# A change to a kernel

A Trainium2 kernel in raw Bass. Each change is traced through the code before it is run; then its result is given, and at the end why.

## The inputs

From the reference program:

~~~python
kernel_name = 'mk_gnn_preln_d1_gnn_r8_3d1fe4'
_drawn_inputs = setup_inputs
def setup_inputs(seed: int=0):
    np.random.seed(seed)
    _w = jnp.asarray
    def _rec_inputs():
        import jax
        import jax.numpy as jnp
        _gk = jax.random.key(seed)
        x = -0.0002117 + 1 * jax.random.normal(jax.random.fold_in(_gk, 1), (12500, 256), jnp.float32)
        src = jax.random.randint(jax.random.fold_in(_gk, 2), (200000,), 0, 12500, jnp.int32)
        dst = jax.random.randint(jax.random.fold_in(_gk, 3), (200000,), 0, 12500, jnp.int32)
        _o = jnp.argsort(dst, stable=True)
        src = src[_o]
        dst = dst[_o]
        return (x, src, dst)
    x, src, dst = _rec_inputs()
    def _L0_gnn_setup():
        import jax, jax.numpy as jnp
        import numpy as np
        N = 12500
        D = 256
        E = 37500
        BN_EPS = 1e-05
        def _batchnorm(x, gamma, beta):
            mean = jnp.mean(x, axis=0)
            var = jnp.var(x, axis=0)
            return (x - mean) * jax.lax.rsqrt(var + BN_EPS) * gamma + beta
        key = jax.random.key(seed)
        ks = jax.random.split(key, 8)
        h = jax.random.normal(ks[0], (N, D), dtype=jnp.float32)
        edge_index = jax.random.randint(ks[1], (2, E), 0, N, dtype=jnp.int64)
        W1 = jax.random.normal(ks[2], (D, 2 * D), dtype=jnp.float32) / np.sqrt(D)
        b1 = jnp.zeros((2 * D,), dtype=jnp.float32)
        g1 = jnp.ones((2 * D,), dtype=jnp.float32)
        bt1 = jnp.zeros((2 * D,), dtype=jnp.float32)
        W2 = jax.random.normal(ks[3], (2 * D, D), dtype=jnp.float32) / np.sqrt(2 * D)
        b2 = jnp.zeros((D,), dtype=jnp.float32)
        g2 = jnp.ones((D,), dtype=jnp.float32)
        bt2 = jnp.zeros((D,), dtype=jnp.float32)
        eps_gin = jnp.zeros((), dtype=jnp.float32)
        return {'h': h, 'edge_index': edge_index, 'W1': W1, 'b1': b1, 'g1': g1, 'bt1': bt1, 'W2': W2, 'b2': b2, 'g2': g2, 'bt2': bt2, 'eps_gin': eps_gin}
    _L0_gnn_all = _L0_gnn_setup()
    _L0_gnn_in = {k: v for k, v in _L0_gnn_all.items() if k in ('W1', 'b1', 'g1', 'bt1', 'W2', 'b2', 'g2', 'bt2', 'eps_gin')}
    del _L0_gnn_all
    return {'x': x, 'src': src, 'dst': dst, 'L0_gnn_W1': _L0_gnn_in['W1'], 'L0_gnn_b1': _L0_gnn_in['b1'], 'L0_gnn_g1': _L0_gnn_in['g1'], 'L0_gnn_bt1': _L0_gnn_in['bt1'], 'L0_gnn_W2': _L0_gnn_in['W2'], 'L0_gnn_b2': _L0_gnn_in['b2'], 'L0_gnn_g2': _L0_gnn_in['g2'], 'L0_gnn_bt2': _L0_gnn_in['bt2'], 'L0_gnn_eps_gin': _L0_gnn_in['eps_gin']}
def setup_inputs(seed=0):
    import zlib
    import numpy as np
    out = dict(_drawn_inputs(seed))
    spreads = {'L0_gnn_b1': (0.0, 0.8),
     'L0_gnn_g1': (1.0, 0.2),
     'L0_gnn_bt1': (0.0, 0.302),
     'L0_gnn_b2': (0.0, 0.8),
     'L0_gnn_g2': (1.0, 0.2),
     'L0_gnn_bt2': (0.0, 0.1)}
    factors = {}
    for name, (base, spread) in spreads.items():
        noise = np.random.default_rng([zlib.crc32(name.encode()), seed]).standard_normal(out[name].shape)
        drawn = base * np.exp(spread * noise) if base else spread * noise
        out[name] = jnp.asarray(drawn.astype(out[name].dtype))
    for name, factor in factors.items():
        out[name] = (out[name] * factor).astype(out[name].dtype)
    return out
~~~

## The kernel

This version passes the check below. Parts that the changes do not touch are left out, as marked.

~~~python
import concourse.bass as bass
from concourse import mybir
from contextlib import ExitStack
P = 128
D = 256
F = 512
DB, FB = D // P, F // P
GT = 8
PG = 2
SLOTS = GT * PG
RG = 4
W = 96
HALF = (W - 1) / 2
LN_EPS = BN_EPS = 1e-5
BANK = 512
Q = 4
QN = Q * P
TB = 3
XU = 8
XW = Q * D
X_FIRST = 4
X_EARLY = 16
SP_QUARTERS = 11
ACT_QUARTERS = 5
H_FROM = 30
H_NODES = 14
HB = 4
ROW_BUFS = 3
PIECE = 16
ROW_BYTES = 4 * D
def ceil(a, b):
    return -(-a // b)
def build(nc, x, src, dst, W1, b1, g1, bt1, W2, b2, g2, bt2, eps_gin, out):
    f32, i32 = mybir.dt.float32, mybir.dt.int32
    ALU = mybir.AluOpType
    ACT = mybir.ActivationFunctionType
    X = mybir.AxisListType.X
    N, E = x.shape[0], src.shape[0]
    NI = ceil(E, P * SLOTS)
    NT = ceil(N, P)
    assert NI == NT and NI >= 4 and N % 4 == 0 and NI * PG <= BANK
    LASTN = N - P * (NT - 1)
    NG, NE = NI * PG, NI * SLOTS
    TILES = ceil(E, P)
    assert ceil(TILES, GT) == NG
    EB = ceil(NE, P)
    FULLB = E // (P * P)
    RROWS = E // P - FULLB * P
    REDGE = E % P
    NZ = NT * P + W
    GW = max(w for w in range(1, BANK + 1) if N % w == 0)
    NW = N // GW
    NQF, NQ = N // QN, ceil(N, QN)
    TAILN = N - NQF * QN
    assert NT % Q == 2 and TAILN == P + LASTN
    ctx = ExitStack()
    with ctx:
        def sb(name, shape, dt=f32):
            return ctx.enter_context(nc.sbuf_tensor(name, shape, dt))
        def sem(name):
            return ctx.enter_context(nc.semaphore(name))
        at_dram = nc.dram_tensor("row_at", (EB, P, P), i32, kind="Internal").ap()
        x_bytes = x.rearrange("n d -> (n d)").bitcast(mybir.dt.uint8)
        h_dram = nc.dram_tensor("h_rows", (N, D), f32, kind="Internal").ap()
        h_bytes = h_dram.rearrange("n d -> (n d)").bitcast(mybir.dt.uint8)
        H_ACT = H_FROM - 1
        def quarters(q, n):
            return q * n // 4
# ... lines 69 to 75 left out
        SP_X = len(sp_groups)
# ... lines 77 to 87 left out
        t_dram = nc.dram_tensor("t_T", (NQ, P, FB, QN), f32, kind="Internal").ap()
# ... lines 89 to 91 left out
        WORK = 7 * XW
        ONCE = [n_early, n_w1, n_sel, n_tb, n_zt, D]
        MAIN = [WORK, sum(ONCE), 2 * EB * P + NE, 3 * GT * D]
        AHEAD2 = NQF - 1
        U_AT = X_EARLY * XW
        X_AFTER_T = (WORK + sum(ONCE[:3])) // XW
        TIN_AT = sum(MAIN[:3]) + GT * D
# ... lines 99 to 136 left out
        ident = sb("ident", [P, P])
# ... lines 138 to 182 left out
        ps = ctx.enter_context(nc.psum_tensor("ps", [P, 8, BANK], f32))
        win_ps = [ps[0:W, b, 0:D] for b in (0, 1)]
        winT_ps = ps[:, 2, 0:DB * W].rearrange("p (f w) -> p f w", w=W)
        hT_ps, hT_last = (a.rearrange("p (f n) -> p f n", n=P) for a in (ps[:, 3, 0:D], ps[:, 7, P:P + D]))
        t_ps = [ps[:, 4 + b, :] for b in range(TB)]
        tr_ps = [[ps[:, 2 + b, :] for b in (0, 1)], [ps[:, 4 + b, :] for b in (0, 1)]]
        misc_ps = ps[:, 6, :]
        base_ps = ps[:, 1, 0:NG]
        zero_ps = ps[:, 0, :].rearrange("p (f n) -> p f n", f=DB)
        prm_ps = ps[:, 5, P:P + 18]
        iota_ps = ps[:, 7, 0:W]
        flag_ps = ps[0:1, 5, 0:P]
        g_ps = ps[:, 0:2, :]
        c_ps = [[ps[:, 2 * b + f, :] for f in range(DB)] for b in (0, 1)]
        o_ps = [ps[:, 4 + 2 * b:6 + 2 * b, :] for b in (0, 1)]
        s_ident, s_iota, s_pad, s_zero, s_w = (sem(n) for n in ("s_ident", "s_iota", "s_pad", "s_zero", "s_w"))
        s_apart = sem("s_apart")
        s_first, s_firstf, s_firstT = sem("s_first"), sem("s_firstf"), sem("s_firstT")
        s_tab = [sem("s_tab_src"), sem("s_tab_dst")]
        s_prm, s_par = sem("s_prm"), sem("s_par")
        s_tabf, s_tr, s_trc = ([sem(f"{a}_{b}") for b in ("src", "dst")] for a in ("s_tabf", "s_tr", "s_trc"))
        s_base, s_pre, s_flagT, s_flag = sem("s_base"), sem("s_pre"), sem("s_flagT"), sem("s_flag")
        s_gd, s_gi, s_gr, s_gs, s_gh, s_gm, s_gp, s_gv, s_gq, s_gend = (
            sem(n) for n in ("s_gd", "s_gi", "s_gr", "s_gs", "s_gh", "s_gm", "s_gp", "s_gv", "s_gq", "s_gend"))
        s_idx0, s_idx = sem("s_idx0"), sem("s_idx")
        s_rows = [sem(f"s_rows{r}") for r in range(RG)]
        s_sprows = [sem(f"s_sprows{b}") for b in range(ROW_BUFS)]
        s_actrows = [sem(f"s_actrows{b}") for b in range(ROW_BUFS)]
        s_actat = [sem(f"s_actat{b}") for b in (0, 1)]
        s_spat = [sem(f"s_spat{b}") for b in (0, 1)]
        s_at, s_atd = sem("s_at"), sem("s_atd")
        s_pl = [sem(f"s_pl{b}") for b in range(HB)]
        s_hd = [sem(f"s_hd{b}") for b in range(HB)]
        s_pbn, s_pmv, s_psd, s_prs, s_pst, s_pn = (sem(n) for n in ("s_pbn", "s_pmv", "s_psd", "s_prs", "s_pst", "s_pn"))
        s_bn, s_mv, s_sd, s_rstd, s_st, s_h, s_sel, s_agg, s_add = (
            sem(n) for n in ("s_bn", "s_mv", "s_sd", "s_rstd", "s_st", "s_h", "s_sel", "s_agg", "s_add"))
        s_xt = [sem("s_xt_even"), sem("s_xt_odd")]
        s_ev, s_wT = sem("s_ev"), sem("s_wT")
        s_xbn, s_xmv, s_xsd, s_xrs, s_xst, s_hx, s_hT, s_hTc, s_zt, s_t, s_tb, s_tst, s_td = (
            sem(n) for n in ("s_xbn", "s_xmv", "s_xsd", "s_xrs", "s_xst", "s_hx", "s_hT", "s_hTc", "s_zt",
                             "s_t", "s_tb", "s_tst", "s_td"))
        s_td_full, s_td_tail = sem("s_td_full"), sem("s_td_tail")
        s_part1, s_part2 = sem("s_part1"), sem("s_part2")
        s_bn1, s_bn2, s_root1, s_root2 = sem("s_bn1"), sem("s_bn2"), sem("s_root1"), sem("s_root2")
        s_tin = [sem(f"s_tin{b}") for b in range(2)]
        s_u, s_c, s_y, s_yst = sem("s_u"), sem("s_c"), sem("s_y"), sem("s_yst")
        s_x = [sem(f"s_x{b}") for b in range(XU)]
        s_o = sem("s_o")
        s_rl, s_oT, s_sum = sem("s_rl"), sem("s_oT"), sem("s_sum")
        NTR = ceil(EB, 4)
        ZW = D
        ZV = 20 * ZW
        ZA = [ZV, ZV + NZ // 4, ZV + NZ * 5 // 12, NZ]
        def wait_apart(eng, s, value):
            eng.wait_ge(s, value)
            eng.sem_inc(s_apart, 1)
        def sp_tile(g, k):
            return g in sp_groups and k == GT - 1
        def act_tile(g, k):
            return g in act_groups and k == GT - 2
        def pool_tiles(g):
            return sum(not sp_tile(g, k) and not act_tile(g, k) for k in range(tiles_of(g)))
        def slot(g):
            return 4 if g % RG == 1 and g >= H_FROM else g % RG
        def rows_of(g, k):
            if sp_tile(g, k):
                return sp_rows[sp_groups.index(g) % ROW_BUFS]
            if act_tile(g, k):
                return act_rows[act_groups.index(g) % ROW_BUFS]
            return rows[slot(g)][:, k, :]
        def row_pieces(first, end, tiles):
            return [divmod(n, P // PIECE) for n in range(first, min(end, tiles * P // PIECE))]
        def batch_rows(b):
            return P if b < NQF else TAILN // 4
        def batch_parts(b):
            return row_parts(batch_rows(b))
        def batch_count(b):
            return 16 * sum(len(batch_parts(j)) for j in range(b % HB, b + 1, HB))
        def batch_nodes(a, b, first, end):
            return a[b * QN + 4 * first:b * QN + 4 * end, :].rearrange("(p j) d -> p j d", j=4)
        def wait_h(eng):
            for b in range(NQ - HB, NQ):
                wait_apart(eng, s_hd[b % HB], batch_count(b))
        def wait_rows(eng, g):
            eng.wait_ge(s_rows[g % RG], 16 * sum(pool_tiles(j) for j in range(g % RG, g + 1, RG)))
            if g in sp_groups:
                j = sp_groups.index(g)
                eng.wait_ge(s_sprows[j % ROW_BUFS], 16 * P * (j // ROW_BUFS + 1))
            if g in act_groups:
                j = act_groups.index(g)
                eng.wait_ge(s_actrows[j % ROW_BUFS], 16 * P * (j // ROW_BUFS + 1))
        def tiles_of(g):
            return min(GT, TILES - g * GT)
        TAB_LOADS = 16 * (bool(FULLB) + bool(RROWS) + bool(REDGE))
        def at_least(i, least):
            return not isinstance(i, int) or i >= least
        def over(eng, first, n, body):
            for i in range(min(first, n)):
                body(i)
            if n > first:
                with eng.Fori(first, n) as i:
                    body(i)
        def chunks(eng, un, n_full, body, tail):
            rounds = n_full // un
            def round_(r):
                for k in range(un):
                    body(r * un + k, k, r)
            if rounds:
                over(eng, 1, rounds, round_)
            for q in range(rounds * un, n_full):
                body(q, q % un, q // un)
            if TAILN:
                tail(n_full, n_full % un, n_full // un)
        def x_place(q, rows_=P):
            if q == NQ - 1:
                return x_tail[0:rows_, :, :]
            return arena[0:rows_, q * XW:(q + 1) * XW].rearrange("p (b n) -> p b n", b=2)
        def last_order(i):
            return (NQF, TAILN // 4) if i == 0 else (i - 1, P)
        def row_parts(rows_):
            return [(0, rows_)] if rows_ % 16 == 0 else [(0, rows_ // 16 * 16), (rows_ // 16 * 16, rows_)]
        def x_loaded(i):
            return 16 * sum(len(row_parts(last_order(j)[1])) for j in range(i % XU, i + 1, XU))
        block = ctx.enter_context(nc.Block())
        @block.sync
        def _(sp):
# ... lines 309 to 333 left out
            def load_node_tile(c, n=P):
# ... lines 335 to 343 left out
                a = x if c < H_NODES else h_dram
                sp.dma_start(xt[c % 2][0:n, :], a[bass.ds(c * P, n), :]).then_inc(s_xt[c % 2], 16)
            def store_t(q):
                sp.wait_ge(s_tb, FB * (q + 1))
                if q < NQF:
                    sp.dma_start(t_dram[q, :, :, :], tb[:, :, :]).then_inc(s_td if q < NQF - 1 else s_td_full, 16)
                else:
                    sp.dma_start(t_dram[q, :, :, 0:TAILN], tb_last[:, :, :]).then_inc(s_td_tail, 16)
            def load_x(i):
                k, r = i % XU, i // XU
                if r:
                    sp.wait_ge(s_x[k], x_loaded(i - XU))
                q, n = last_order(i)
                for a, b in row_parts(n):
                    sp.dma_start(x_place(i)[a:b, :, :],
                                 x[q * QN + 4 * a:q * QN + 4 * b, :].rearrange("(p b k) d -> p b (k d)", b=2, k=2)
                                 ).then_inc(s_x[k], 16)
            def load_at(j):
                b, p = divmod(sp_groups[j] * GT + GT - 1, P)
                sp.dma_start(sp_at[j % 2], at_dram[b, p:p + 1, :]).then_inc(s_spat[j % 2], 16)
# ... lines 364 to 383 left out
            def pieces_of_pass(c):
                if c < H_NODES:
                    return row_pieces(quarters(SP_QUARTERS, c), quarters(SP_QUARTERS, c + 1), SP_X)
                c -= H_NODES
                return [(SP_X + j, m) for j, m in row_pieces(quarters(SP_QUARTERS, c), quarters(SP_QUARTERS, c + 1),
                                                            len(sp_groups) - SP_X)]
            def load_t(q, k, r, n=QN):
                if at_least(q, 2):
                    sp.wait_ge(s_u, FB * (q - 1))
                sp.dma_start(tin[:, k % 2, :, 0:n],
                             t_dram[bass.ds(q, 1), :, :, 0:n].rearrange("c p f n -> p (c f) n")
                             ).then_inc(s_tin[k % 2], 16)
            T_AHEAD = 2
# ... lines 397 to 418 left out
            store_t(NQF - 1)
            sp.wait_ge(s_add, NG)
            for q in range(X_FIRST):
                load_x(q)
# ... lines 423 to 425 left out
            for q in range(NQF):
# ... lines 427 to 430 left out
                if X_FIRST + q == X_AFTER_T:
                    sp.wait_ge(s_td_full, 16)
                    sp.wait_ge(s_td_tail, 16)
                if X_FIRST + q < min(X_EARLY, NQF):
                    load_x(X_FIRST + q)
            sp.wait_ge(s_td_tail, 16)
            load_t(NQF, NQF, 0, TAILN)
            last = [NQ - 1 - (NQ - 1 - b) % 2 for b in (0, 1)]
            at_u = U_AT // XW
            in_1, in_0 = ceil(TIN_AT + FB * QN, XW), (U_AT + 2 * FB * QN) // XW
            for m, end, s, v in ((in_1, NQF, s_u, FB * (last[1] + 1)),
                                 (in_0, in_1, s_u, FB * (last[0] + 1)),
                                 (at_u + 2, in_0, s_c, last[1] + 1),
                                 (at_u, at_u + 2, s_c, last[0] + 1)):
                for i in range(m, end):
                    sp.wait_ge(s, v)
                    load_x(i)
            sp.wait_ge(s_rl, 2 * DB)
            load_x(NQ - 1)
        @block.gpsimd
        def _(pool):
            nc.gpsimd.memset(tab_i[0][:, EB - 1, :], 0).then_inc(s_pad, 1)
            nc.gpsimd.memset(tab_i[1][:, EB - 1, :], N).then_inc(s_pad, 1)
            nc.gpsimd.memset(ident[:, :], 0.0).then_inc(s_ident, 1)
            pool.wait_ge(s_ident, 1)
            nc.gpsimd.affine_select(out=ident[:, :], in_=ident[:, :], compare_op=ALU.not_equal, fill=1.0, base=0,
                                    pattern=[[-1, P]], channel_multiplier=1).then_inc(s_ident, 1)
            nc.gpsimd.iota(sched, pattern=[[P, NI], [0, PG]], base=-P,
                           channel_multiplier=0).then_inc(s_iota, 1)
            nc.gpsimd.iota(iota_w[:, :], pattern=[[1, W]], base=0, channel_multiplier=0,
                           allow_small_or_imprecise_dtypes=True).then_inc(s_iota, 1)
            def gather(g):
                if g == PG:
                    pool.wait_ge(s_trc[1], NTR)
                    wait_apart(pool, s_trc[0], NTR)
                    wait_apart(pool, s_atd, 16)
                if g >= RG:
                    wait_apart(pool, s_agg, g - RG + 1)
                if g == H_FROM:
                    wait_h(pool)
                for k in range(tiles_of(g)):
                    if sp_tile(g, k) or act_tile(g, k):
                        continue
                    t = g * GT + k
                    if t == 0:
                        wait_apart(pool, s_idx0, 16)
                    if t == 1:
                        wait_apart(pool, s_idx, 1)
                    at = idx[:, t:t + 1] if g < PG else src_i[:, t:t + 1]
                    nc.gpsimd.indirect_dma_start(
                        out=rows[slot(g)][:, k, :], out_offset=None, in_=(x if g < H_FROM else h_dram)[:, :],
                        in_offset=bass.IndirectOffsetOnAxis(ap=at, axis=0)).then_inc(s_rows[g % RG], 16)
            for g in range(RG):
                gather(g)
            pool.wait_ge(s_flag, 1)
            ok = pool.value_load(flag[0:1, 0:1], min_val=0, max_val=1)
            with pool.If(ok < 1):
                nc.gpsimd.iota(g_iota, pattern=[[1, GW]], base=0, channel_multiplier=0,
                               allow_small_or_imprecise_dtypes=True).then_inc(s_iota, 1)
                with pool.Fori(0, TILES) as t:
                    wait_apart(pool, s_gi, t + 1)
                    nc.gpsimd.indirect_dma_start(
                        out=g_row, out_offset=None, in_=x[:, :],
                        in_offset=bass.IndirectOffsetOnAxis(ap=g_idx, axis=0)).then_inc(s_gr, 16)
            for g in range(RG, NG):
                gather(g)
            def store_out(i):
                pool.wait_ge(s_sum, i + 1)
                q, n = last_order(i)
                for a, b in row_parts(n):
                    nc.gpsimd.dma_start(
                        out[q * QN + 4 * a:q * QN + 4 * b, :].rearrange("(p b k) d -> p b (k d)", b=2, k=2),
                        x_place(i)[a:b, :, :]).then_inc(s_o, 16)
            for i in range(NQ):
                store_out(i)
            pool.wait_ge(s_o, 16 * sum(len(row_parts(last_order(i)[1])) for i in range(NQ)))
        @block.vector
        def _(dve):
            V = nc.vector
            def partial_moments(rows_of, stats, s_stats):
                for r, o in zip(rows_of, stats):
                    last = V.bn_stats(o, r)
                last.then_inc(s_stats, 1)
            def moments(stats, mean_var, s_stats, s_mean, v):
                wait_apart(dve, s_stats, v)
                for o, m in zip(stats, mean_var):
                    last = V.bn_aggr(m, o)
                last.then_inc(s_mean, 1)
            def scale_and_shift(mean, std, shift, s_root, s_inv, s_done, v):
                dve.wait_ge(s_root, v)
                V.reciprocal(std, std).then_inc(s_inv, 1)
                dve.wait_ge(s_inv, v)
                V.scalar_tensor_tensor(shift, mean, -1.0, std, ALU.mult, ALU.mult).then_inc(s_done, 1)
            done = [0]
            def own(instruction):
                done[0] += 1
                instruction.then_inc(s_par, 1)
                dve.wait_ge(s_par, done[0])
            def zero(first, end):
                for n in range(first, end):
                    last = V.tensor_copy(aggT[:, :, n * ZW:(n + 1) * ZW], zero_ps)
                return last
            own(V.memset(row0, 0.0))
            own(V.memset(row0[0:1, :], 1.0))
            own(V.memset(ps[:, 0, :], 0.0))
            zero(0, 2)
            dve.wait_ge(s_first, 16)
# ... lines 538 to 543 left out
            for b in range(NTR):
                w = min(4, EB - 4 * b) * P
                dve.wait_ge(s_tr[1], b + 1)
                V.tensor_copy(dst_f[:, 4 * b * P:4 * b * P + w], tr_ps[1][b % 2][:, 0:w]).then_inc(s_trc[1], 1)
            def statistics(g):
                n = tiles_of(g)
                wait_rows(dve, g)
                partial_moments([rows_of(g, k) for k in range(n)], [st[:, g % 2, k, :] for k in range(n)],
                                s_bn)
            def mean_and_var(g):
                if g >= 2:
                    dve.wait_ge(s_h, g - 1)
                n = tiles_of(g)
                moments([st[:, g % 2, k, :] for k in range(n)], [mv[:, g % 2, k, :] for k in range(n)], s_bn, s_mv,
                        g + 1)
            def one_over(std, s_root, s_inv, v):
                dve.wait_ge(s_root, v)
                V.reciprocal(std, std).then_inc(s_inv, 1)
            def shift_of(mean, std, shift, s_inv, s_done, v):
                dve.wait_ge(s_inv, v)
                V.scalar_tensor_tensor(shift, mean, -1.0, std, ALU.mult, ALU.mult).then_inc(s_done, 1)
            def inverse(g):
                one_over(mv[:, g % 2, :, 1], s_sd, s_rstd, g + 1)
            def shift(g):
                shift_of(mv[:, g % 2, :, 0], mv[:, g % 2, :, 1], nb[:, g % 2, :], s_rstd, s_st, g + 1)
            def selection(g):
                if g >= 2:
                    dve.wait_ge(s_agg, g - 1)
                V.tensor_tensor(sel[:, g % 2, :, :],
                                rel[:, g * GT:(g + 1) * GT].unsqueeze(2).to_broadcast([P, GT, W]),
                                iota_ps.unsqueeze(1).to_broadcast([P, GT, W]), ALU.is_equal).then_inc(s_sel, 1)
            zero(8, 20).then_inc(s_zero, 1)
            statistics(0)
# ... lines 577 to 587 left out
            own(V.tensor_scalar(chk[:, 2:3], chk[:, 0:1], -1.0, 2 * HALF, ALU.mult, ALU.add))
            V.tensor_reduce(chk[:, 3:4], chk[:, 1:3], X, ALU.min).then_inc(s_pre, 1)
            statistics(1)
            dve.wait_ge(s_flagT, 2)
# ... lines 592 to 595 left out
            dve.wait_ge(s_par, done[0] + 2)
            V.tensor_copy(base_i[:, :], misc_ps[0:1, 0:NG]).then_inc(s_pre, 1)
            dve.wait_ge(s_flag, 1)
            ok = dve.value_load(flag[0:1, 0:1], min_val=0, max_val=1)
            dve.wait_ge(s_zero, 4)
            dve.wait_ge(s_pre, 2)
            with dve.If(ok < 1):
                dve.wait_ge(s_iota, 3)
                V.memset(g_nb, 0.0).then_inc(s_gd, 1)
                with dve.Fori(0, TILES) as t:
                    own = t * (4 + 2 * NW) + 1
                    dve.wait_ge(s_gd, own)
                    V.tensor_copy(g_idx, src_i[:, bass.ds(t, 1)]).then_inc(s_gi, 1)
                    V.tensor_copy(g_dst, dst_f[:, bass.ds(t, 1)]).then_inc(s_gd, 1)
                    dve.wait_ge(s_gr, 16 * t + 16)
                    V.bn_stats(g_stat, g_row).then_inc(s_gd, 1)
# ... lines 612 to 631 left out
            def add_window(w):
                at = dve.value_load(base_i[0:1, w:w + 1], min_val=0, max_val=NT * P)
                dve.wait_ge(s_wT, w + 1)
                if w >= 1:
                    dve.wait_ge(s_add, w)
                z = aggT[:, :, bass.ds(at, W)]
                V.tensor_tensor(z, z, winT_ps, ALU.add).then_inc(s_add, 1)
            def rows_of_node_tile(c):
                return P if c < NT - 1 else LASTN
            def statistics_node_tile(c):
                n = rows_of_node_tile(c)
                dve.wait_ge(s_xt[c % 2], 16 * (c // 2) + 16)
                partial_moments([xt[c % 2][0:n, :]], [xst[0:n, :]], s_xbn)
            def mean_and_var_node_tile(c):
                n = rows_of_node_tile(c)
                if c >= 1:
                    dve.wait_ge(s_hx, c)
                moments([xst[0:n, :]], [xmv[0:n, :]], s_xbn, s_xmv, c + 1)
            def inverse_node_tile(c):
                n = rows_of_node_tile(c)
                one_over(xmv[0:n, 1:2], s_xsd, s_xrs, c + 1)
            def shift_node_tile(c):
                n = rows_of_node_tile(c)
                shift_of(xmv[0:n, 0:1], xmv[0:n, 1:2], xnb[0:n, :], s_xrs, s_xst, c + 1)
            def z_tile(c):
                n, q, at = rows_of_node_tile(c), c // Q, c % Q * P
                dve.wait_ge(s_hT, c + 1)
                dve.wait_ge(s_add, min(PG * (c + 2), NG))
                if q >= 2 and c % Q == 0:
                    dve.wait_ge(s_t, FB * (q - 1))
                hT = hT_ps if c < NT - 1 else hT_last
                V.scalar_tensor_tensor(zt[q % 2][:, :, at:at + n], hT[:, :, 0:n], eps1[:, 0:1],
                                       aggT[:, :, c * P:c * P + n], ALU.mult, ALU.add).then_inc(s_zt, 1)
            def t_stats(q, m):
                dve.wait_ge(s_tb, FB * q + m + 1)
                t = tb if q < NQF else tb_last
                at = 3 + 6 * (q - NQF + 1)
                o = st1[:, m, q * 6:q * 6 + 6] if q < NQF - 1 else last1[:, m, at:at + 6]
                V.bn_stats(o, t[:, m, :]).then_inc(s_tst, 1)
            def statistics_batch(b):
                n = batch_rows(b)
                dve.wait_ge(s_pl[b % HB], batch_count(b))
                partial_moments([hb[b % HB][0:n, j, :] for j in range(4)], [pst[0:n, j, :] for j in range(4)], s_pbn)
            def mean_and_var_batch(b):
                n = batch_rows(b)
                if b >= 2:
                    dve.wait_ge(s_pn, b - 1)
                moments([pst[0:n, j, :] for j in range(4)], [pmv[0:n, b % 2, j, :] for j in range(4)], s_pbn, s_pmv,
                        b + 1)
            def inverse_batch(b):
                one_over(pmv[0:batch_rows(b), b % 2, :, 1], s_psd, s_prs, b + 1)
            def shift_batch(b):
                n = batch_rows(b)
                shift_of(pmv[0:n, b % 2, :, 0], pmv[0:n, b % 2, :, 1], pnb[0:n, b % 2, :], s_prs, s_pst, b + 1)
            def first_chunks_moments(last_, stats_, f, chunks_, s_part):
                V.bn_aggr(last_[:, f, 1:3], stats_[:, f, 0:chunks_ * 6]).then_inc(s_part, 1)
            def as_partial(last_, blocks, chunks_, s_part):
                dve.wait_ge(s_part, blocks + 1)
                V.tensor_scalar(last_[:, :, 2], last_[:, :, 2], float(chunks_ * QN), None, ALU.mult).then_inc(s_part, 1)
            def step(g):
                if 2 <= g < H_FROM:
                    statistics(g)
                if g % 2 == 0 and 0 <= (g - 4) // 2 < H_NODES:
                    statistics_node_tile((g - 4) // 2)
                if g <= H_FROM:
                    inverse(g - 1)
                if g % 2 == 1 and 0 <= (g - 5) // 2 < H_NODES:
                    inverse_node_tile((g - 5) // 2)
                if 0 <= g - 2 < NQ:
                    inverse_batch(g - 2)
                if g < H_FROM:
                    mean_and_var(g)
                if g % 2 == 0 and 0 <= (g - 4) // 2 < H_NODES:
                    mean_and_var_node_tile((g - 4) // 2)
                if g <= H_FROM:
                    shift(g - 1)
                if g % 2 == 1 and 0 <= (g - 5) // 2 < H_NODES:
                    shift_node_tile((g - 5) // 2)
                if 0 <= g - 2 < NQ:
                    shift_batch(g - 2)
                q, m = divmod(g - 2 * PG * Q, PG * Q)
                if q >= 0 and m < FB:
                    t_stats(q, m)
                if g >= 4:
                    add_window(g - 4)
                selection(g)
                if g % 2 == 1 and g >= 7:
                    z_tile((g - 7) // 2)
                if g - 1 < NQ:
                    statistics_batch(g - 1)
                    mean_and_var_batch(g - 1)
            for g in range(1, NG - 4):
                step(g)
            a, c, q = NG - 4, NT - 4, NQF - 2
            selection(a)
            add_window(a - 4)
            add_window(a - 3)
            z_tile(c - 1)
            t_stats(q, 0)
            selection(a + 1)
            add_window(a - 2)
            t_stats(q, 1)
            add_window(a - 1)
            z_tile(c)
            t_stats(q, 2)
            selection(a + 2)
            add_window(a)
            t_stats(q, 3)
            V.memset(last1[:, :, 0], float((NQF - 1) * QN)).then_inc(s_part1, 1)
            V.memset(last2[:, :, 0], float(AHEAD2 * QN)).then_inc(s_part2, 1)
            dve.wait_ge(s_tst, FB * (NQF - 1))
            for m in range(FB):
                first_chunks_moments(last1, st1, m, NQF - 1, s_part1)
            as_partial(last1, FB, NQF - 1, s_part1)
            selection(a + 3)
            add_window(a + 1)
            z_tile(c + 1)
            for m in range(2):
                t_stats(NQF - 1, m)
            add_window(a + 2)
            for m in range(2, FB):
                t_stats(NQF - 1, m)
            add_window(a + 3)
            z_tile(c + 2)
            z_tile(c + 3)
            for m in range(FB):
                t_stats(NQF, m)
            def batch_norm(last_, mean_var, gT, btT, scale, shift, tmp, blocks, s_own, s_root, s_part, s_stats, v):
                dve.wait_ge(s_part, blocks + 2)
                dve.wait_ge(s_stats, v)
                for f in range(blocks):
                    last = V.bn_aggr(mean_var[:, f, :], last_[:, f, :])
                last.then_inc(s_own, 1)
                dve.wait_ge(s_root, 1)
                V.reciprocal(tmp[:, :], tmp[:, :]).then_inc(s_own, 1)
                dve.wait_ge(s_own, 2)
                V.tensor_tensor(scale[:, :], tmp[:, :], gT, ALU.mult).then_inc(s_own, 1)
# ... lines 769 to 771 left out
                V.tensor_tensor(shift[:, :], btT, tmp[:, :], ALU.subtract).then_inc(s_own, 1)
            batch_norm(last1, mv1, g1T, bt1T, sc1, sh1, tmp1, FB, s_bn1, s_root1, s_part1, s_tst, FB * NQ)
            def y_chunk(q):
                n = QN if q < NQF else TAILN
                dve.wait_ge(s_c, q + 1)
                for f in range(DB):
                    y = aggT[:, f, q * QN:q * QN + n]
                    last = V.scalar_tensor_tensor(y, c_ps[q % 2][f][:, 0:n], b2T[:, f:f + 1], y, ALU.add, ALU.add)
                last.then_inc(s_y, 1)
                dve.wait_ge(s_y, q + 1)
                for f in range(DB):
                    at = 3 + 6 * (q - AHEAD2)
                    o = st2[:, f, q * 6:q * 6 + 6] if q < AHEAD2 else last2[:, f, at:at + 6]
                    last = V.bn_stats(o, aggT[:, f, q * QN:q * QN + n])
                last.then_inc(s_yst, 1)
            for q in range(AHEAD2):
# ... lines 788 to 795 left out
            def residual(i):
                n = last_order(i)[1]
                dve.wait_ge(s_x[i % XU], x_loaded(i))
                dve.wait_ge(s_oT, i + 1)
                V.tensor_tensor(x_place(i, n), o_ps[i % 2][0:n, :, :], x_place(i, n), ALU.add).then_inc(s_sum, 1)
            for i in range(NQ):
                residual(i)
        @block.scalar
        def _(act):
            S = nc.scalar
            act.preload_act_table(ACT.Sqrt)
            def zero_step(n):
                S.memzero(aggT[:, :, ZA[n]:ZA[n + 1]]).then_inc(s_zero, 1)
# ... lines 809 to 818 left out
            def root(g):
                act.wait_ge(s_mv, g + 1)
                var = mv[:, g % 2, :, 1]
                S.activation(var, var, ACT.Sqrt, bias=LN_EPS).then_inc(s_sd, 1)
            def rows_of_node_tile(c):
                return P if c < NT - 1 else LASTN
            def root_node_tile(c):
                n = rows_of_node_tile(c)
                act.wait_ge(s_xmv, c + 1)
                S.activation(xmv[0:n, 1:2], xmv[0:n, 1:2], ACT.Sqrt, bias=LN_EPS).then_inc(s_xsd, 1)
            def normalise(g, first=0, end=GT):
                if first == 0:
                    act.wait_ge(s_st, g + 1)
                n = tiles_of(g)
                for k in range(first, min(end, n)):
                    last = S.activation(rows_of(g, k), rows_of(g, k), ACT.Relu,
                                        bias=nb[:, g % 2, k:k + 1], scale=mv[:, g % 2, k, 1:2])
                if end >= n:
                    last.then_inc(s_h, 1)
            def root_batch(b):
                n = batch_rows(b)
                act.wait_ge(s_pmv, b + 1)
                S.activation(pmv[0:n, b % 2, :, 1], pmv[0:n, b % 2, :, 1], ACT.Sqrt, bias=LN_EPS).then_inc(s_psd, 1)
            def norm_batch(b):
                n = batch_rows(b)
                act.wait_ge(s_pst, b + 1)
                for j in range(4):
                    last = S.activation(hb[b % HB][0:n, j, :], hb[b % HB][0:n, j, :], ACT.Relu,
                                        bias=pnb[0:n, b % 2, j:j + 1], scale=pmv[0:n, b % 2, j, 1:2])
                last.then_inc(s_pn, 1)
            def store_batch(b):
                act.wait_ge(s_pn, b + 1)
                for first, end in batch_parts(b):
                    act.dma_start(batch_nodes(h_dram, b, first, end), hb[b % HB][first:end, :, :]
                                  ).then_inc(s_hd[b % HB], 16)
            def load_batch(b):
                act.wait_ge(s_hd[b % HB], batch_count(b - HB))
                for first, end in batch_parts(b):
                    act.dma_start(hb[b % HB][first:end, :, :], batch_nodes(x, b, first, end)).then_inc(s_pl[b % HB], 16)
            def norm_node_tile(c):
                n = rows_of_node_tile(c)
                act.wait_ge(s_xst, c + 1)
                if c >= 1:
                    act.wait_ge(s_hT, c)
                S.activation(hx[0:n, :], xt[c % 2][0:n, :], ACT.Relu, bias=xnb[0:n, :], scale=xmv[0:n, 1:2]
                             ).then_inc(s_hx, 1)
            def keep_hT(c):
                n = rows_of_node_tile(c)
                act.wait_ge(s_zt, c + 1)
                hT = hT_ps if c < NT - 1 else hT_last
                S.copy(aggT[:, :, c * P:c * P + n], hT[:, :, 0:n]).then_inc(s_hTc, 1)
            def keep_window(w):
                act.wait_ge(s_agg, w + 1)
                if w >= 2:
                    act.wait_ge(s_wT, w - 1)
                S.copy(win_sb[w % 2], win_ps[w % 2]).then_inc(s_ev, 1)
            def t_and_b1(q, m):
                act.wait_ge(s_t, FB * q + m + 1)
                if 1 <= q < NQF:
                    if m == 0:
                        act.wait_ge(s_td, 16 * q)
                    act.wait_ge(s_tst, FB * (q - 1) + m + 1)
                t, n = (tb, QN) if q < NQF else (tb_last, TAILN)
                S.activation(t[:, m, :], t_ps[(FB * q + m) % TB][:, 0:n], ACT.Identity, bias=b1T[:, m:m + 1], scale=1.0
                             ).then_inc(s_tb, 1)
            root(0)
            zero_step(2)
# ... lines 886 to 894 left out
            def load_at(j):
                b, p = divmod(act_groups[j] * GT + GT - 2, P)
                act.dma_start(act_at[j % 2], at_dram[b, p:p + 1, :]).then_inc(s_actat[j % 2], 16)
# ... lines 898 to 916 left out
            def step(g):
                if 0 <= g - 3 < NQ:
                    store_batch(g - 3)
                if HB <= g < NQ:
                    load_batch(g)
                if g <= H_FROM:
                    normalise(g - 1)
                if g < H_FROM:
                    root(g)
                if g == H_ACT:
                    wait_h(act)
                if g >= H_ACT:
                    for j, m in row_pieces(quarters(ACT_QUARTERS, g - H_ACT), quarters(ACT_QUARTERS, g - H_ACT + 1),
                                           len(act_groups)):
                        load_rows(j, m)
                if g % 2 == 0 and g >= 4:
                    if (g - 4) // 2 < H_NODES:
                        root_node_tile((g - 4) // 2)
                    if g >= 8:
                        keep_hT((g - 8) // 2)
                if g >= 2:
                    keep_window(g - 2)
                if g % 2 == 1 and 0 <= (g - 5) // 2 < H_NODES:
                    norm_node_tile((g - 5) // 2)
                q, m = divmod(g - 2 * PG * Q + 1, PG * Q)
                if q >= 0 and m < FB:
                    t_and_b1(q, m)
                if 0 <= g - 2 < NQ:
                    norm_batch(g - 2)
                if g - 1 < NQ:
                    root_batch(g - 1)
            for g in range(1, NG - 4):
                step(g)
            a, c, q = NG - 4, NT - 4, NQF - 2
            keep_window(a - 2)
            keep_hT(c - 2)
            t_and_b1(q, 1)
            keep_window(a - 1)
            t_and_b1(q, 2)
            keep_hT(c - 1)
            keep_window(a)
            t_and_b1(q, 3)
            keep_hT(c)
            keep_window(a + 1)
            keep_hT(c + 1)
            for m in range(2):
                t_and_b1(NQF - 1, m)
            keep_window(a + 2)
            for m in range(2, FB):
                t_and_b1(NQF - 1, m)
            keep_window(a + 3)
            for m in range(FB):
                t_and_b1(NQF, m)
            keep_hT(c + 2)
            keep_hT(c + 3)
            def batch_root(mean_var, tmp, s_own, s_root):
                act.wait_ge(s_own, 1)
                S.activation(tmp[:, :], mean_var[:, :, 1], ACT.Sqrt, bias=BN_EPS).then_inc(s_root, 1)
            batch_root(mv1, tmp1, s_bn1, s_root1)
            act.wait_ge(s_bn1, 5)
            def relu1(q, k, r, n=QN):
                act.wait_ge(s_tin[k % 2], 32 * r + 16 * (k // 2) + 16)
                if at_least(q, 2):
                    act.wait_ge(s_c, q - 1)
                for f in range(FB):
                    S.activation(u[:, k % 2, f, 0:n], tin[:, k % 2, f, 0:n], ACT.Relu, bias=sh1[:, f:f + 1],
                                 scale=sc1[:, f:f + 1]).then_inc(s_u, 1)
# ... lines 984 to 986 left out
            def relu2(i):
                q, n = last_order(i)
                if i >= 2:
                    act.wait_ge(s_oT, i - 1)
                for f in range(DB):
                    S.activation(rl[i % 2][:, f, 0:4 * n], aggT[:, f, q * QN:q * QN + 4 * n], ACT.Relu,
                                 bias=sh2[:, f:f + 1], scale=sc2[:, f:f + 1]).then_inc(s_rl, 1)
            for i in range(NQ):
                relu2(i)
        @block.tensor
        def _(pe):
            T = nc.tensor
            pe.wait_ge(s_ident, 2)
            pe.wait_ge(s_firstf, 1)
            T.transpose(misc_ps[:, 0:SLOTS], first_f, ident[0:SLOTS, 0:SLOTS]).then_inc(s_firstT, 1)
            def table(n, banks):
                pe.wait_ge(s_tabf[n], 1)
                for b in banks:
                    if b >= 2:
                        pe.wait_ge(s_trc[n], b - 1)
                    for m in range(min(4, EB - 4 * b)):
                        last = T.transpose(tr_ps[n][b % 2][:, m * P:(m + 1) * P], tab_f[n][:, 4 * b + m, :],
                                           ident[:, :])
                    last.then_inc(s_tr[n], 1)
            table(1, range(NTR))
            table(0, range(1))
            pe.wait_ge(s_trc[1], NTR)
            pe.wait_ge(s_par, 2)
            T.matmul(misc_ps[:, 0:NG], row0, dst_f[:, 0:NE:GT], start=True, stop=True).then_inc(s_base, 1)
            table(0, range(1, NTR))
            def aggregate(g):
                if g >= 2:
                    pe.wait_ge(s_ev, g - 1)
                pe.wait_ge(s_sel, g + 1)
                if g < H_FROM:
                    pe.wait_ge(s_h, g + 1)
                else:
                    wait_rows(pe, g)
                n = tiles_of(g)
                for k in range(n):
                    last = T.matmul(win_ps[g % 2], sel[:, g % 2, k, :], rows_of(g, k),
                                    start=k == 0, stop=k == n - 1)
                last.then_inc(s_agg, 1)
            def transpose_window(w):
                pe.wait_ge(s_ev, w + 1)
                if w >= 1:
                    pe.wait_ge(s_add, w)
                for f in range(DB):
                    last = T.transpose(winT_ps[:, f, :], win_sb[w % 2][:, f * P:(f + 1) * P], ident[0:W, 0:W])
                last.then_inc(s_wT, 1)
            def transpose_h(c):
                n = P if c < NT - 1 else LASTN
                if c < H_NODES:
                    pe.wait_ge(s_hx, c + 1)
                else:
                    pe.wait_ge(s_xt[c % 2], 16 * (c // 2 + 1))
                h = hx if c < H_NODES else xt[c % 2]
                if 1 <= c < NT - 1:
                    pe.wait_ge(s_hTc, c)
                if c == NT - 1:
                    pe.wait_ge(s_sel, NG)
                hT = hT_ps if c < NT - 1 else hT_last
                for f in range(DB):
                    last = T.transpose(hT[:, f, 0:n], h[0:n, f * P:(f + 1) * P], ident[0:n, 0:n])
                last.then_inc(s_hT, 1)
            def times_W1(q, m, first=0, end=Q):
                pe.wait_ge(s_zt, min(Q * q + end, NT))
                if FB * q + m >= TB:
                    pe.wait_ge(s_tb, FB * q + m - TB + 1)
                a, b = first * P, min(end * P, QN if q < NQF else TAILN)
                for k in range(DB):
                    last = T.matmul(t_ps[(FB * q + m) % TB][:, a:b], W1s[:, k, m * P:(m + 1) * P], zt[q % 2][:, k, a:b],
                                    start=k == 0, stop=k == DB - 1)
                if end == Q:
                    last.then_inc(s_t, 1)
            pe.wait_ge(s_prm, 16 * 7)
            T.transpose(prm_ps, prm[:, :], ident[0:18, 0:18]).then_inc(s_flagT, 1)
            pe.wait_ge(s_pre, 1)
            T.transpose(flag_ps, chk[:, 3:4], ident[:, :]).then_inc(s_flagT, 1)
            pe.wait_ge(s_flag, 1)
            ok = pe.value_load(flag[0:1, 0:1], min_val=0, max_val=1)
            with pe.If(ok < 1):
                with pe.Fori(0, TILES) as t:
                    wait_apart(pe, s_gh, t + 1)
                    with pe.Fori(0, NW) as w:
                        pe.wait_ge(s_gm, t * NW + w + 1)
                        for f in range(DB):
                            last = T.matmul(g_ps[:, f, 0:GW], g_h[:, f * P:(f + 1) * P], g_sel, start=True, stop=True)
                        last.then_inc(s_gp, 1)
                pe.wait_ge(s_gend, 1)
            def step(g):
                if g % 2 == 1 and g >= 7:
                    transpose_h((g - 7) // 2)
                aggregate(g - 1)
                if g >= 3:
                    transpose_window(g - 3)
                q, m = divmod(g - 2 * PG * Q + 2, PG * Q)
                if q >= 0 and m < FB:
                    times_W1(q, m)
            pe.wait_ge(s_w, 16)
            for g in range(1, NG - 4):
                step(g)
            a, c, q = NG - 4, NT - 4, NQF - 2
            transpose_window(a - 3)
            aggregate(a - 1)
            transpose_h(c - 1)
            times_W1(q, 2)
            transpose_window(a - 2)
            aggregate(a)
            transpose_window(a - 1)
            times_W1(q, 3)
            transpose_h(c)
            aggregate(a + 1)
            transpose_window(a)
            transpose_h(c + 1)
            transpose_window(a + 1)
            for m in range(TB):
                times_W1(NQF - 1, m)
            aggregate(a + 2)
            transpose_h(c + 2)
            times_W1(NQF - 1, 3)
            transpose_h(c + 3)
            transpose_window(a + 2)
            aggregate(a + 3)
            transpose_window(a + 3)
            for m in range(FB):
                times_W1(NQF, m)
            def keep_warm(n, bank):
                for _ in range(n):
                    T.matmul(ps[:, bank, 0:P], ident[:, :], ident[:, :], start=True, stop=True)
            keep_warm(26, 1)
            pe.wait_ge(s_w, 32)
            def times_W2(q, k, r, n=QN):
                if at_least(q, 2):
                    pe.wait_ge(s_y, q - 1)
                for m in range(DB):
                    for f in range(FB):
                        if m == 0:
                            pe.wait_ge(s_u, FB * q + f + 1)
                        last = T.matmul(c_ps[k % 2][m][:, 0:n], W2s[:, f, m * P:(m + 1) * P], u[:, k % 2, f, 0:n],
                                        start=f == 0, stop=f == FB - 1)
                last.then_inc(s_c, 1)
            chunks(pe, 4, NQF, times_W2, lambda q, k, r: times_W2(q, k, r, TAILN))
            keep_warm(16, 7)
            def transpose_out(i):
                n = last_order(i)[1]
                if i >= 2:
                    pe.wait_ge(s_sum, i - 1)
                for f in range(DB):
                    pe.wait_ge(s_rl, DB * i + f + 1)
                    for m in range(4):
                        at = (m % 2) * D + f * P
                        last = T.transpose(o_ps[i % 2][0:n, m // 2, at:at + P],
                                           rl[i % 2][:, f, m:4 * n:4], ident[:, :])
                last.then_inc(s_oT, 1)
            for i in range(NQ):
                transpose_out(i)
_INS = ["x", "src", "dst", "L0_gnn_W1", "L0_gnn_b1", "L0_gnn_g1", "L0_gnn_bt1", "L0_gnn_W2", "L0_gnn_b2",
        "L0_gnn_g2", "L0_gnn_bt2", "L0_gnn_eps_gin"]
def kernel(**inputs):
# ... lines 1147 to 1151 left out
    for name in _INS:
# ... lines 1153 to 1156 left out
        args.append(nc.dram_tensor(f"in_{name}", a.shape, mybir.dt.from_np(a.dtype), kind="ExternalInput").ap())
    out = nc.dram_tensor("out", inputs["x"].shape, mybir.dt.float32, kind="ExternalOutput").ap()
# ... lines 1159 to 1162 left out
~~~

## The check

Each version is built for the chip and then run in the instruction-level simulator with its race detector on. The run must end, and the outputs must be finite and agree with the reference within bounds. A version can fail by a data race, a semaphore race, a deadlock, NaN or inf, wrong values, a read of memory that it has not written, or a refusal by the build. The simulator fills memory that was never written with NaN and refuses most reads of bytes that still belong to an earlier tile.

## Change 1, to the kernel above

~~~diff
--- before.py
+++ after.py
@@ -25,6 +25,8 @@
 H_FROM = 30
 H_NODES = 14
 HB = 4
+LAST = 4
+HALF_G = GT // 2
 ROW_BUFS = 3
 PIECE = 16
 ROW_BYTES = 4 * D
@@ -206,6 +208,7 @@
             sem(n) for n in ("s_gd", "s_gi", "s_gr", "s_gs", "s_gh", "s_gm", "s_gp", "s_gv", "s_gq", "s_gend"))
         s_idx0, s_idx = sem("s_idx0"), sem("s_idx")
         s_rows = [sem(f"s_rows{r}") for r in range(RG)]
+        s_half = [[sem(f"s_half{g}_{h}") for h in (0, 1)] for g in range(LAST)]
         s_sprows = [sem(f"s_sprows{b}") for b in range(ROW_BUFS)]
         s_actrows = [sem(f"s_actrows{b}") for b in range(ROW_BUFS)]
         s_actat = [sem(f"s_actat{b}") for b in (0, 1)]
@@ -240,6 +243,8 @@
             return g in sp_groups and k == GT - 1
         def act_tile(g, k):
             return g in act_groups and k == GT - 2
+        def half_rows(g, k):
+            return s_half[g - NG + LAST][k // HALF_G]
         def pool_tiles(g):
             return sum(not sp_tile(g, k) and not act_tile(g, k) for k in range(tiles_of(g)))
         def slot(g):
@@ -447,6 +452,15 @@
                     load_x(i)
             sp.wait_ge(s_rl, 2 * DB)
             load_x(NQ - 1)
+            def store_out(i):
+                sp.wait_ge(s_sum, i + 1)
+                q, n = last_order(i)
+                for a, b in row_parts(n):
+                    sp.dma_start(out[q * QN + 4 * a:q * QN + 4 * b, :].rearrange("(p b k) d -> p b (k d)", b=2, k=2),
+                                 x_place(i)[a:b, :, :]).then_inc(s_o, 16)
+            for i in range(NQ):
+                store_out(i)
+            sp.wait_ge(s_o, 16 * sum(len(row_parts(last_order(i)[1])) for i in range(NQ)))
         @block.gpsimd
         def _(pool):
             nc.gpsimd.memset(tab_i[0][:, EB - 1, :], 0).then_inc(s_pad, 1)
@@ -479,7 +493,8 @@
                     at = idx[:, t:t + 1] if g < PG else src_i[:, t:t + 1]
                     nc.gpsimd.indirect_dma_start(
                         out=rows[slot(g)][:, k, :], out_offset=None, in_=(x if g < H_FROM else h_dram)[:, :],
-                        in_offset=bass.IndirectOffsetOnAxis(ap=at, axis=0)).then_inc(s_rows[g % RG], 16)
+                        in_offset=bass.IndirectOffsetOnAxis(ap=at, axis=0)
+                        ).then_inc(s_rows[g % RG] if g < NG - LAST else half_rows(g, k), 16)
             for g in range(RG):
                 gather(g)
             pool.wait_ge(s_flag, 1)
@@ -494,16 +509,6 @@
                         in_offset=bass.IndirectOffsetOnAxis(ap=g_idx, axis=0)).then_inc(s_gr, 16)
             for g in range(RG, NG):
                 gather(g)
-            def store_out(i):
-                pool.wait_ge(s_sum, i + 1)
-                q, n = last_order(i)
-                for a, b in row_parts(n):
-                    nc.gpsimd.dma_start(
-                        out[q * QN + 4 * a:q * QN + 4 * b, :].rearrange("(p b k) d -> p b (k d)", b=2, k=2),
-                        x_place(i)[a:b, :, :]).then_inc(s_o, 16)
-            for i in range(NQ):
-                store_out(i)
-            pool.wait_ge(s_o, 16 * sum(len(row_parts(last_order(i)[1])) for i in range(NQ)))
         @block.vector
         def _(dve):
             V = nc.vector
@@ -743,14 +748,12 @@
             for m in range(FB):
                 first_chunks_moments(last1, st1, m, NQF - 1, s_part1)
             as_partial(last1, FB, NQF - 1, s_part1)
-            selection(a + 3)
             add_window(a + 1)
             z_tile(c + 1)
-            for m in range(2):
+            selection(a + 3)
+            for m in range(FB):
                 t_stats(NQF - 1, m)
             add_window(a + 2)
-            for m in range(2, FB):
-                t_stats(NQF - 1, m)
             add_window(a + 3)
             z_tile(c + 2)
             z_tile(c + 3)
@@ -959,11 +962,9 @@
             keep_hT(c)
             keep_window(a + 1)
             keep_hT(c + 1)
-            for m in range(2):
+            for m in range(FB):
                 t_and_b1(NQF - 1, m)
             keep_window(a + 2)
-            for m in range(2, FB):
-                t_and_b1(NQF - 1, m)
             keep_window(a + 3)
             for m in range(FB):
                 t_and_b1(NQF, m)
@@ -1020,10 +1021,12 @@
                 pe.wait_ge(s_sel, g + 1)
                 if g < H_FROM:
                     pe.wait_ge(s_h, g + 1)
-                else:
+                elif g < NG - LAST:
                     wait_rows(pe, g)
                 n = tiles_of(g)
                 for k in range(n):
+                    if g >= NG - LAST and k % HALF_G == 0:
+                        pe.wait_ge(half_rows(g, k), 16 * min(HALF_G, n - k))
                     last = T.matmul(win_ps[g % 2], sel[:, g % 2, k, :], rows_of(g, k),
                                     start=k == 0, stop=k == n - 1)
                 last.then_inc(s_agg, 1)
@@ -1087,6 +1090,9 @@
             for g in range(1, NG - 4):
                 step(g)
             a, c, q = NG - 4, NT - 4, NQF - 2
+            def keep_warm(n, bank):
+                for _ in range(n):
+                    T.matmul(ps[:, bank, 0:P], ident[:, :], ident[:, :], start=True, stop=True)
             transpose_window(a - 3)
             aggregate(a - 1)
             transpose_h(c - 1)
@@ -1096,24 +1102,28 @@
             transpose_window(a - 1)
             times_W1(q, 3)
             transpose_h(c)
+            transpose_window(a)
+            for m in range(TB):
+                times_W1(NQF - 1, m, 0, Q - 1)
             aggregate(a + 1)
-            transpose_window(a)
             transpose_h(c + 1)
             transpose_window(a + 1)
             for m in range(TB):
-                times_W1(NQF - 1, m)
+                times_W1(NQF - 1, m, Q - 1, Q)
+            times_W1(NQF - 1, 3)
             aggregate(a + 2)
             transpose_h(c + 2)
-            times_W1(NQF - 1, 3)
             transpose_h(c + 3)
             transpose_window(a + 2)
+            idle = 4 + FB * NQF % TB
+            pe.wait_ge(s_tb, FB * NQF - TB + 1)
+            keep_warm(8, idle)
             aggregate(a + 3)
+            keep_warm(3, idle)
             transpose_window(a + 3)
+            keep_warm(10, idle)
             for m in range(FB):
                 times_W1(NQF, m)
-            def keep_warm(n, bank):
-                for _ in range(n):
-                    T.matmul(ps[:, bank, 0:P], ident[:, :], ident[:, :], start=True, stop=True)
             keep_warm(26, 1)
             pe.wait_ge(s_w, 32)
             def times_W2(q, k, r, n=QN):
~~~

### Trace

1. The diff, in order.
 - New constants `LAST = 4` and `HALF_G = 4`.
 - Eight new semaphores `s_half[g][h]`.
 - `half_rows` maps (g, k) to `s_half[g - NG + LAST][k // 4]`.
 - `store_out` and its final `s_o` wait move from the Pool queue to the SP queue, after `load_x(NQ - 1)`.
 - The gathers of the last four groups increment `s_half` instead of `s_rows`.
 - Vector tail: `selection(a + 3)` moves behind `z_tile(c + 1)`, and `t_stats(NQF - 1, 0..3)` all precede `add_window(a + 2)`.
 - Scalar tail: all four `t_and_b1(NQF - 1, m)` precede `keep_window(a + 2)`.
 - `aggregate`: the last four groups wait per half.
 - Tensor tail: `keep_warm` is defined earlier. `times_W1(NQF - 1, 0..2)` is split into columns 0:384 and 384:512. The order changes, and 21 warming matmuls go to bank `idle`.

2. Numbers. N=12500, E=200000, NI=NT=98, NG=196, TILES=1563, NQF=24, NQ=25, LASTN=84, TAILN=212. So a=192, c=94, q=22. The last group has 1563-1560=3 tiles. The semaphore names number about 117 before and 125 after.

3. Half counts. The last groups are 192 to 195, giving indices 0 to 3. For n=8 the PE waits for 64 at k=0 and 64 at k=4; four gathers of 16 each give 64. For 195, n=3: the wait is 16*min(4,3)=48 at k=0, three gathers give 48, and k=4 is never reached. Every wait is for the full total of its semaphore, so early per-engine completions of several DMAs cannot satisfy it (the Trainium skill's DMA page warns that only full counts mean landed data).

4. Could a tile of 192..194 come from SP or ACT? Then `continue` skips its gather, the half reaches 48, and the wait for 64 hangs. `sp_groups` and `act_groups` are formed in lines left out. The printed ACT loop loads pieces only in `step(g)` with g up to 191, at most 5*163//4=203 pieces, or 25 tiles. That bounds the count, not the group numbers. The question stays open; no printed line puts such a group there.

5. Old counters. `s_rows[r]` is now waited on only for g below 192. `wait_rows` sums j up to g, so 191 asks only for gathers that still increment it. `statistics` uses it below 30. Slot reuse in `gather` still waits for `s_agg` at g-3, so rows are free before being overwritten.

6. SP stores. All `load_x` calls precede `store_out(0)`. Do those loads wait on stores? They stand behind waits on `s_add`, `s_td_full`, `s_td_tail`, `s_u`, `s_c`, `s_rl >= 4` and earlier `s_x`, among others. `relu2(0)` and `relu2(1)` have no `s_oT` wait, so `s_rl` reaches 4. None needs `s_o`. `store_out(i)` waits `s_sum >= i + 1`, set by `residual(i)` on completion. Each i has its own place, and no load rewrites it later. Plain fp32 copies are legal on SP. Tail n=53 gives parts 0:48 and 48:53, as in the loads. `s_o` is waited on once, for its full total.

7. Tensor entry to the tail. Step 191 leaves `times_W1(22,1)`, `aggregate(190)` and `transpose_window(188)` issued. New order: tW189, agg191, tH93, W1(22,2), tW190, agg192, tW191, W1(22,3), tH94, tW192, first part of W1(23,0..2), agg193, tH95, tW193, second part, W1(23,3), agg194, tH96, tH97, tW194, warm, agg195, warm, tW195, warm, W1(24,·).

8. Is tW192 before agg193 blocked? It waits `s_ev >= 193`: keep_window(192) needs agg192 (issued) and `s_wT` 191. It waits `s_add >= 192`: add_window(191) needs tW191, and on Vector follows t_stats(22,1), needing `s_tb` 90 from W1(22,1). All are issued ahead of it.

9. First part of W1(23,m): `s_zt >= min(92+3, 98)` = 95, that is z_tile(94), needing tH94 and `s_add` 192. Both are available. Its `s_tb` waits are 90, 91, 92; the last is t_and_b1(22,3), behind keep_window(192) and keep_hT(93) on Scalar, neither needing agg193. No cycle. It reads `zt[1]` columns 0:384 (tiles 92..94), while z_tile(95) writes 384:512, which is disjoint.

10. Second part: `s_zt >= 96` needs z_tile(95), hence tH95 and `s_add` 194. add_window(193) needs tW193, which precedes the second part on PE. tH95 needs keep_hT(94), behind t_and_b1(22,3). tW193 needs keep_window(193) (agg193) and add_window(192), behind selection(194), which needs agg192. The moved `selection(195)` is no longer in front of these. All close.

11. Does the second start in the bank destroy the first columns? Banks are 4+92%3=6, then 4 and 5. Both k matmuls of columns 0:384 end before columns 384:512 begin. The Trainium skill's PSUM page says a first matmul clears the bits of the bank and keeps the data; no accumulation is pending on 0:384. `s_t` is incremented only when `end == Q`, so Scalar waits for 93 and meets the completed second part. The count remains one per (q,m).

12. W1(23,3) uses bank 6 and waits `s_tb >= 93`: t_and_b1(23,0) is behind keep_window(193) and keep_hT(95), which need only issued work, plus `s_td >= 368` from store_t(22), which waits `s_tb` 92. Where SP issues that store is left out. `load_node_tile`'s waits are partly left out too; reuse of a two-deep `xt` for tile 97 would need only transpose_h(95), already issued. t_stats(22,m) supplies 89..92 of `s_tst`.

13. Scalar and Vector: t_and_b1(23,3) needs `s_t` 96 from W1(23,3), now ahead of agg194. t_stats(23,0..3) need `s_tb` 93..96, preceded by selection(195), which needs agg193. Then keep_window(194) follows agg194, and tW194 needs it and add_window(193). add_window(194) follows tW194. agg194 needs selection(194), done. agg195 needs `s_ev` 194 and `s_sel` 196. The chain ends.

14. tH97 writes bank 7, whose `iota_ps` Vector reads. Its `s_sel >= NG` wait covers selection(195), and that does not depend on tH96. No bank collision there.

15. Idle bank: `4 + FB * NQF % TB` = 4+96%3 = 4. Its last reader is t_and_b1(23,1), since 93%3=0. The wait is for 96-3+1=94, exactly that read's completion. W1(24,0) also uses bank 4, later on the same in-order PE, with `start=True`, and covers the 212 columns read. `keep_warm` is defined before its first use. Nothing else uses bank 4 then; `o_ps` comes much later. `winT` in bank 2 and `hT` in bank 3 are untouched.

16. `aggT` order: z_tile(94) waits 192 windows, z_tile(95) 194, and 96 and 97 wait for 196; each add stands before its reader. add_window(193) runs beside keep_hT(94) possibly, but z_tile's bound says windows beyond 191 do not reach tile 94. tW195 awaits `s_ev` 196, so `keep_warm(26, 1)` still follows the last read of bank 1.

17. Weighing: no certain fault was found. The printed waits form no cycle, and the split accumulation is sound. The riskiest new access is warming bank 4 between Scalar reads, closed by `pe.wait_ge(s_tb, FB * NQF - TB + 1)`. The residual risk is a hang if an unseen group list reaches 192..194. The forecast is a pass.

Verdict before the run: it passes the check (chance of passing: 84 in 100).

### Result

The version passed the check. It also gave the right result on a Trainium2 chip.

## Why change 1 passed

A near version failed with a data race:

~~~text
PsumBankConflict: PSUM bank conflict (core 0): DVE READ(ps) and the earlier PE WRITE(ps) both use PSUM bank 7, partitions 0-31, and nothing orders them: the earlier instruction is PE instruction #2400 and engine DVE is only synchronized with PE instructions through #2390.
Prior Instruction I-24679 :  PE Matmult out=[dt.float32@ps_set+3968:[[4096, 128], [1, 128]]] in=[dt.float32@ident_set:[[128, 128], [1, 128]], dt.float32@ident_set:[[128, 128], [1, 128]]] start_tensor_calc=True stop_tensor_calc=True tile_size=(128, 128) tile_position=(0, 0) 
[cut]
~~~

From that version to this one:

~~~diff
--- before.py
+++ after.py
@@ -1091,7 +1091,7 @@
                 step(g)
             a, c, q = NG - 4, NT - 4, NQF - 2
-            def keep_warm(n, bank, at=0):
+            def keep_warm(n, bank):
                 for _ in range(n):
-                    T.matmul(ps[:, bank, at:at + P], ident[:, :], ident[:, :], start=True, stop=True)
+                    T.matmul(ps[:, bank, 0:P], ident[:, :], ident[:, :], start=True, stop=True)
             transpose_window(a - 3)
             aggregate(a - 1)
@@ -1116,9 +1116,11 @@
             transpose_h(c + 3)
             transpose_window(a + 2)
-            keep_warm(8, 7, 3 * P)
+            idle = 4 + FB * NQF % TB
+            pe.wait_ge(s_tb, FB * NQF - TB + 1)
+            keep_warm(8, idle)
             aggregate(a + 3)
-            keep_warm(3, 7, 3 * P)
+            keep_warm(3, idle)
             transpose_window(a + 3)
-            keep_warm(10, 7, 3 * P)
+            keep_warm(10, idle)
             for m in range(FB):
                 times_W1(NQF, m)
~~~

The easiest place to break was the bank the new warming matmuls write. Here `idle = 4 + FB * NQF % TB` is 4 + 96 % 3 = 4. That bank's last pending reader is `t_and_b1(23, 1)`, whose increment makes `s_tb` 94, exactly what `pe.wait_ge(s_tb, FB * NQF - TB + 1)` awaits. The next use, `times_W1(NQF, 0)`, is on the same queue and starts afresh.

The near version warmed bank 7 at `3 * P`. The message's offset 3968 is 7*512 + 384, so the write missed `hT_last`, columns 128 to 383, but shared its bank and partitions. The Vector engine reads `hT_last` in `z_tile(c + 3)`, and nothing orders that read against warming matmuls issued after the last PE work it waited for. The message puts the write at PE #2400 and the known sync at #2390. A gap of ten fits `keep_warm(10, 7, 3 * P)` after `transpose_window(a + 3)`, so that pair is likely; the message does not name the read.

The deciding rule, from the message and the skill's PSUM page, is that engines must be ordered by bank and quadrant, disjoint columns included. By that page the overlap raises a collision on trn2; the near version on a chip is not run.

The split of `times_W1(NQF - 1, m)` holds because each column range finishes its own group.

The trace in hindsight. The forecast was right. Step 15 decided it: bank 4, last reader at `s_tb` 94, wait for 94, and a fresh start by the next real matmul. The recounts agree, among them 117 semaphores before and eight added, half waits of 64 and 48, `s_zt` 95 and 96, and `s_tb` 93 for the fourth block.

Step 4 left open which groups `sp_groups` and `act_groups` hold, and step 12 rested on left-out SP lines. The run ended, so no SP or ACT tile starved a half wait and `store_t(22)` was issued in time. Step 14 cleared bank 7 for the transpose; it had no cause to consider warming there.

To carry over. When filler matmuls are added to keep the PE busy, take every read and write of the whole PSUM bank by another engine, not only of the columns written, and find what puts the last such access before them and the later ones after them.
